# A change to a kernel

A Trainium2 kernel in Tile for eight cores. Each change is traced through the code before it is run; then its result is given, and at the end why.

## The inputs

From the reference program:

~~~python
kernel_name = 'mk_audio_tower_d1_tok_audfeat1024_r4_675259'
~~~

The reference program's inputs, by name, type and shape, before any split over the cores:

~~~text
x: bfloat16 [8, 750, 256]
L0_tok_W: bfloat16 [256, 768]
L0_tok_b: bfloat16 [256]
L0_attn_Wk: bfloat16 [256, 256]
L0_attn_Wq: bfloat16 [256, 256]
L0_attn_Wv: bfloat16 [256, 256]
L0_attn_Wp: bfloat16 [256, 256]
L0_attn_bp: bfloat16 [256]
L0_ffn_w1: bfloat16 [4, 256, 1024]
L0_ffn_b1: bfloat16 [4, 1024]
L0_ffn_w2: bfloat16 [4, 1024, 256]
L0_ffn_b2: bfloat16 [4, 256]
L0_ffn_wr: bfloat16 [256, 4]
L0_ffn_br: bfloat16 [4]
~~~

## The kernel

This version passes the check below.

~~~python
import numpy as np
import ml_dtypes
import concourse.bass as bass
import concourse.tile as tile
from concourse import mybir
BF = mybir.dt.bfloat16
F32 = mybir.dt.float32
ACT = mybir.ActivationFunctionType
ALU = mybir.AluOpType
AX = mybir.AxisListType
ENG = mybir.EngineType
T = 744
TS = [128, 128, 128, 128, 128, 104]
Q0 = [0, 384]
QN = [384, 360]
EXP_SET = "natural_log_exp_and_others"
GELU_SET = "gelu_and_others"
def input_shard_spec():
    return {"x": (("core_a", "core_b", "hbm"), None, None)}
def _consts():
    ident = np.eye(128, dtype=np.float32)
    mix = np.zeros((3, 128, 128), np.float32)
    onesp = np.zeros((3, 128, 128), np.float32)
    for k in range(3):
        for a in range(4):
            for b in range(4):
                if a != b:
                    mix[k, 32 * a, 32 * b + k] = 1.0
        for b in range(4):
            onesp[k, 0:4, 32 * b + k] = 1.0
    row0 = np.zeros((128, 128), np.float32)
    row0[0, :] = 1.0
    return np.concatenate([ident, row0, *mix, *onesp], axis=1).astype(ml_dtypes.bfloat16)
def _cf():
    p = np.arange(128)
    even = ((p % 32) < 16).astype(np.float32)
    tri = np.zeros((4, 4), np.float32)
    for e in range(4):
        for j in range(e):
            tri[e, j] = 1.0
    eps = np.full((128, 1), 1e-5, np.float32)
    hm = (p[:, None] // 16 == np.arange(8)[None, :]).astype(np.float32)
    return np.concatenate(
        [even[:, None], 1 - even[:, None], np.tile(tri.reshape(1, 16), (128, 1)), eps, hm], axis=1
    ).astype(np.float32)
def kernel(tc, ins, outs):
    nc = tc.nc
    out = outs[0]
    x = ins["x"]
    V, S, G, PE = nc.vector, nc.scalar, nc.gpsimd, nc.tensor
    cdram = nc.inline_tensor(_consts(), name="kconst_bf")
    cfdram = nc.inline_tensor(_cf(), name="kconst_f")
    with (
        tc.sbuf_pool(name="per", bufs=1) as per,
        tc.sbuf_pool(name="work", bufs=2) as work,
        tc.sbuf_pool(name="pp", bufs=3) as pp,
        tc.psum_pool(name="psS", bufs=3) as psS,
        tc.psum_pool(name="psO", bufs=1) as psO,
        tc.psum_pool(name="psM", bufs=1) as psM,
    ):
        cb = per.tile([128, 8, 128], BF, name="cb")
        cf = per.tile([128, 27], F32, name="cf")
        xs = per.tile([128, 6, 256], BF, name="xs")
        tw = per.tile([128, 2, 768], BF, name="tw")
        aw = per.tile([128, 4, 2, 256], BF, name="aw")
        w1 = [per.tile([128, 2, 1024], BF, name=f"w1_{e}") for e in range(4)]
        w2 = [per.tile([128, 8, 256], BF, name=f"w2_{e}") for e in range(4)]
        b1r = per.tile([32, 128], BF, name="b1r")
        b2r = per.tile([4, 256], BF, name="b2r")
        wr = per.tile([128, 2, 4], BF, name="wr")
        bb = per.tile([128, 2, 256], BF, name="bb")
        brb = per.tile([128, 4], BF, name="brb")
        xT = [per.tile([128, 2, 512], BF, name="xTa"), per.tile([128, 2, 384], BF, name="xTb")]
        twT = per.tile([128, 6, 256], BF, name="twT")
        awT = [per.tile([128, 2, 256], BF, name=f"awT{i}") for i in range(4)]
        h = [per.tile([128, 256], F32, name=f"h{i}") for i in range(6)]
        hn = [per.tile([128, 3, 256], BF, name=f"hn{i}") for i in range(2)]
        hnT = [per.tile([128, 2, 384], BF, name=f"hnT{i}") for i in range(2)]
        qT = [per.tile([128, 2, 384], BF, name=f"qT{i}") for i in range(2)]
        kT = [per.tile([128, 2, 2, 384], BF, name=f"kT{i}") for i in range(2)]
        v1 = [per.tile([128, 3, 16, 17], BF, name=f"v1_{i}") for i in range(2)]
        b1c = per.tile([128, 32], F32, name="b1c")
        gpad = per.tile([128, 32], BF, name="gpad")
        cg = per.tile([128, 256], BF, name="cg")
        dmat = per.tile([128, 3, 256], BF, name="dmat")
        y = [per.tile([128, 3, 256], BF, name=f"y{i}") for i in range(2)]
        yT = [per.tile([128, 2, 384], BF, name=f"yT{i}") for i in range(2)]
        xnT = [per.tile([128, 2, 384], BF, name=f"xnT{i}") for i in range(2)]
        gt = [per.tile([128, 3, 4], F32, name=f"gt{i}") for i in range(2)]
        gp = [per.tile([128, 4, 32], BF, name=f"gp{i}") for i in range(2)]
        ot = [per.tile([128, 3, 256], BF, name=f"ot{i}") for i in range(2)]
        hT = [[per.tile([128, 8, 384], BF, name=f"hT{e}")] for e in range(4)]
        rcs = [per.tile([128, 2, 3, 8, 1], F32, name=f"rc{i}") for i in range(2)]
        flag = [per.tile([1, 1], mybir.dt.int32, name=f"flag{i}") for i in range(2)]
        every = per.tile([128, 8, 6, 256], BF, name="every")
        nc.sync.dma_start(xs[:, 0:4, :], x[0, 0:512, :].rearrange("(t p) d -> p t d", p=128))
        nc.scalar.dma_start(tw[:], ins["L0_tok_W"][:, :].rearrange("(c p) d -> p c d", p=128))
        nc.sync.dma_start(cb[:, 0:2, :], cdram[:, 0:256].rearrange("p (k c) -> p k c", c=128))
        for i, n in ((0, "Wq"), (1, "Wk"), (2, "Wv"), (3, "Wp")):
            eng = nc.scalar if i % 2 == 0 else nc.sync
            eng.dma_start(aw[:, i, :, :], ins["L0_attn_" + n][:, :].rearrange("(c p) d -> p c d", p=128))
        V.memset(bb[:], 0.0)
        G.dma_start(cf[:], cfdram[:, :])
        nc.sync.dma_start(bb[0:1, 0, :], ins["L0_tok_b"][:].unsqueeze(0))
        nc.sync.dma_start(xs[:, 4, :], x[0, 512:640, :])
        nc.sync.dma_start(xs[0:110, 5, :], x[0, 640:750, :])
        nc.sync.dma_start(bb[0:1, 1, :], ins["L0_attn_bp"][:].unsqueeze(0))
        nc.sync.dma_start(b1r[:], ins["L0_ffn_b1"][:, :].rearrange("e (m p) -> (e m) p", p=128))
        nc.sync.dma_start(wr[:], ins["L0_ffn_wr"][:, :].rearrange("(c p) e -> p c e", p=128))
        nc.sync.dma_start(brb[:], ins["L0_ffn_br"][:].unsqueeze(0).broadcast_to([128, 4]))
        for e in range(4):
            nc.sync.dma_start(w1[e][:], ins["L0_ffn_w1"][e, :, :].rearrange("(c p) h -> p c h", p=128))
        nc.sync.dma_start(b2r[:], ins["L0_ffn_b2"][:, :])
        nc.sync.dma_start(cb[:, 2:8, :], cdram[:, 256:1024].rearrange("p (k c) -> p k c", c=128))
        for e in range(4):
            nc.sync.dma_start(w2[e][:], ins["L0_ffn_w2"][e, :, :].rearrange("(m p) d -> p m d", p=128))
        ident = cb[:, 0, :]
        row0 = cb[:, 1, :]
        onesc = per.tile([128, 1], BF, name="onesc")
        V.memset(onesc[:], 1.0)
        V.memset(v1[0][:, :, :, 16:17], 1.0)
        V.memset(v1[1][:, :, :, 16:17], 1.0)
        G.memset(cg[:], 0.0)
        G.memset(gp[0][:], 0.0)
        G.memset(gp[1][:], 0.0)
        G.memset(ot[1][:, 2, :], 0.0)
        V.memset(rcs[0][:], 1.0)
        V.memset(rcs[1][:], 1.0)
        man = tc.manual_schedule(engines={ENG.PE, ENG.Activation})
        man.__enter__()
        S.preload_act_table_set(EXP_SET)
        def big(dt=F32, n=512):
            return psS.tile([128, 2, n], dt, name="S", tag="S")
        def misc(shape, dt=F32):
            return psM.tile(shape, dt, name="m", tag="m")
        def xpose_x(g):
            tl = range(0, 4) if g == 0 else range(4, 6)
            p = big(BF, 1024)
            for c in range(2):
                for k, i in enumerate(tl):
                    n = 128 if i < 5 else 110
                    PE.transpose(p[:, c, k * 128:k * 128 + n], xs[0:n, i, c * 128:(c + 1) * 128], ident[0:n, 0:n])
            w = 512 if g == 0 else 238
            if g == 0:
                V.tensor_copy(xT[0][:, 0, :], p[:, 0, 0:w])
                S.copy(xT[0][:, 1, :], p[:, 1, 0:w])
            else:
                V.tensor_copy(xT[1][:, :, 0:128], xT[0][:, :, 384:512])
                V.tensor_copy(xT[1][:, :, 128:128 + w], p[:, :, 0:w])
        def xpose_tw():
            p = big(BF, 1024)
            for o in range(2):
                for k in range(6):
                    PE.transpose(p[:, o, k * 128:(k + 1) * 128], tw[:, o, k * 128:(k + 1) * 128], ident)
            V.tensor_copy(twT[:, :, 0:128], p[:, 0, 0:768].rearrange("p (k o) -> p k o", k=6))
            S.copy(twT[:, :, 128:256], p[:, 1, 0:768].rearrange("p (k o) -> p k o", k=6))
        def xpose_aw(w0, e0, e1):
            p = big(BF, 1024)
            for m in range(2):
                for o in range(2):
                    for c in range(2):
                        PE.transpose(p[:, m, (c * 2 + o) * 128:(c * 2 + o + 1) * 128], aw[:, w0 + m, o, c * 128:(c + 1) * 128], ident)
            for m, e in ((0, e0), (1, e1)):
                dst, src = awT[w0 + m][:].rearrange("p c q -> p (c q)"), p[:, m, 0:512]
                if e == "v":
                    V.tensor_copy(dst, src)
                else:
                    S.copy(dst, src)
        def conv(hf, w):
            p = [psS.tile([128, 4, 256], F32, name="S", tag="S")]
            st = work.tile([128, 3, 6], F32, name="st")
            mv = work.tile([128, 3, 2], F32, name="mv")
            rs = work.tile([128, 3], F32, name="rs")
            if hf == 1:
                V.memset(mv[:], 1.0)
            for k in range(3):
                n = TS[3 * hf + k]
                pk = p[0][0:n, k, :]
                PE.matmul(pk, row0[:, 0:n], bb[:, 0, :], start=True, stop=False)
                for j in range(3):
                    for c in range(2):
                        t0 = k * 128 + 3 * j
                        PE.matmul(pk, xT[hf][:, c, t0:t0 + n], twT[:, j * 2 + c, :], start=False, stop=(j == 2 and c == 1))
                V.bn_stats(st[0:n, k, :], pk)
                V.bn_aggr(mv[0:n, k, :], st[0:n, k, :])
            S.activation(rs[:], mv[:, :, 1], ACT.Ln, bias=cf[:, 18:19])
            S.activation(rs[:], rs[:], ACT.Exp, scale=-0.5)
            for k in range(3):
                n = TS[3 * hf + k]
                V.tensor_scalar(hn[hf][0:n, k, :], p[0][0:n, k, :], mv[0:n, k, 0:1], rs[0:n, k:k + 1], op0=ALU.subtract, op1=ALU.mult)
            for k in range(3):
                n = TS[3 * hf + k]
                if hf == 0:
                    S.copy(h[k][:], p[0][:, k, :])
                else:
                    V.tensor_copy(h[3 + k][0:n, :], p[0][0:n, k, :])
        def xpose(dst, src, hf, psum):
            for c in range(2):
                for k in range(3):
                    n = TS[3 * hf + k]
                    PE.transpose(psum[:, c, k * 128:k * 128 + n], src[0:n, k, c * 128:(c + 1) * 128], ident[0:n, 0:n])
            V.tensor_copy(dst[:, :, 0:QN[hf]], psum[:, :, 0:QN[hf]])
        def qk(hf):
            n = QN[hf]
            for hg in range(2):
                p = big()
                for w in range(2):
                    for c in range(2):
                        PE.matmul(p[:, w, 0:n], awT[w][:, c, hg * 128:(hg + 1) * 128], hnT[hf][:, c, 0:n], start=(c == 0), stop=(c == 1))
                if hf == 0:
                    S.copy(qT[hf][:, hg, 0:n], p[:, 0, 0:n])
                    V.tensor_scalar(kT[hf][:, hg, 0, 0:n], p[:, 1, 0:n], cf[:, 0:1], None, op0=ALU.mult)
                    S.activation(kT[hf][:, hg, 1, 0:n], p[:, 1, 0:n], ACT.Copy, scale=cf[:, 1:2])
                else:
                    V.tensor_copy(qT[hf][:, hg, 0:n], p[:, 0, 0:n])
                    V.tensor_scalar(kT[hf][:, hg, 0, 0:n], p[:, 1, 0:n], cf[:, 0:1], None, op0=ALU.mult)
                    V.tensor_scalar(kT[hf][:, hg, 1, 0:n], p[:, 1, 0:n], cf[:, 1:2], None, op0=ALU.mult)
        def vproj(hf):
            p = psS.tile([128, 4, 256], F32, name="S", tag="S")
            for k in range(3):
                n = TS[3 * hf + k]
                for c in range(2):
                    PE.matmul(p[0:n, k, :], hnT[hf][:, c, k * 128:k * 128 + n], awT[2][:, c, :], start=(c == 0), stop=(c == 1))
                V.tensor_copy(v1[hf][0:n, k, :, 0:16], p[0:n, k, :].rearrange("p (h d) -> p h d", h=16))
        UNITS = [
            [[(0, 0, 384)], [(1, 128, 256), (2, 256, 128)]],
            [[(0, 0, 360)], [(1, 0, 360)], [(2, 0, 360)], [(3, 0, 360)], [(4, 128, 232), (5, 256, 104)]],
        ]
        po_t = {}
        def unit_qk(hf, hg, pr, u):
            par, s0 = pr // 2, 2 * (pr % 2)
            st = big()
            for a in range(2):
                off = 0
                for (kt, qo, n) in UNITS[hf][u]:
                    sp, kn = 32 * (s0 + a), TS[kt]
                    PE.matmul(
                        st[0:kn, a, off:off + n],
                        kT[kt // 3][sp:sp + 32, hg, par, (kt % 3) * 128:(kt % 3) * 128 + kn],
                        qT[hf][sp:sp + 32, hg, qo:qo + n],
                        start=True, stop=True, tile_position=(sp, 0), skip_group_check=True,
                    )
                    off += n
            return st
        def unit_exp(hf, u, st, P):
            off = 0
            for (kt, qo, n) in UNITS[hf][u]:
                kn = TS[kt]
                S.activation(P[0:kn, :, kt, qo:qo + n], st[0:kn, :, off:off + n], ACT.Exp, scale=0.25)
                off += n
                if kt >= 3 * hf:
                    G.affine_select(
                        P[0:kn, :, kt, qo:qo + kn], P[0:kn, :, kt, qo:qo + kn],
                        pattern=[[0, 2], [1, kn]], compare_op=ALU.is_ge, fill=0.0, base=0, channel_multiplier=-1,
                    )
        def av(hf, hg, pr, P):
            par, s0 = pr // 2, 2 * (pr % 2)
            if (hf, hg) not in po_t:
                po_t[hf, hg] = psO.tile([128, 3, 136], F32, name="po", tag="po")
            po = po_t[hf, hg]
            for a in range(2):
                hl = 2 * (s0 + a) + par
                for qt in range(3):
                    g = hf * 3 + qt
                    n = TS[g]
                    for kt in range(g + 1):
                        kn = TS[kt]
                        PE.matmul(
                            po[0:n, qt, hl * 17:hl * 17 + 17],
                            P[0:kn, a, kt, qt * 128:qt * 128 + n],
                            v1[kt // 3][0:kn, kt % 3, hg * 8 + hl, :],
                            start=(kt == 0), stop=(kt == g), skip_group_check=True,
                        )
        def norm(hf, hg):
            po = po_t[hf, hg]
            pv = po[:].rearrange("p t (h d) -> p t h d", d=17)
            rc = rcs[hf][:, hg]
            for (a, b, n) in ([(0, 3, 128)] if hf == 0 else [(0, 2, 128), (2, 3, 104)]):
                V.reciprocal(rc[0:n, a:b], pv[0:n, a:b, :, 16:17])
                V.tensor_tensor(
                    y[hf][0:n, a:b, hg * 128:(hg + 1) * 128].rearrange("p t (h d) -> p t h d", d=16),
                    pv[0:n, a:b, :, 0:16], rc[0:n, a:b].broadcast_to([n, b - a, 8, 16]), op=ALU.mult)
        def check(hf):
            r = rcs[hf][:].rearrange("p a b c d -> p (a b c d)")
            mm = work.tile([128, 2], F32, name="mm")
            ok = work.tile([128, 2], F32, name="ok")
            bad = work.tile([128, 1], BF, name="bad")
            V.tensor_reduce(mm[:, 0:1], r, axis=AX.X, op=ALU.max)
            V.tensor_reduce(mm[:, 1:2], r, axis=AX.X, op=ALU.min)
            V.tensor_scalar(ok[:, 0:1], mm[:, 0:1], 1e20, None, op0=ALU.is_le)
            V.tensor_scalar(ok[:, 1:2], mm[:, 1:2], 1e-30, ok[:, 0:1], op0=ALU.is_ge, op1=ALU.mult)
            V.tensor_scalar(bad[:], ok[:, 1:2], -1.0, 1.0, op0=ALU.mult, op1=ALU.add)
            pf = misc([1, 1])
            PE.matmul(pf[:], bad[:], onesc[:], start=True, stop=True)
            V.tensor_copy(flag[hf][:], pf[:])
        def safe_attention(hf):
            wk = [min(384, T - 384 * b) for b in range(hf + 1)]
            with tc.For_i(0, 8, 1) as hl:
                for hg in range(2):
                    qm = work.tile([128, 384], BF, name="qm")
                    V.tensor_scalar(qm[:], qT[hf][:, hg, :], cf[:, bass.ds(hl + 19, 1)], None, op0=ALU.mult)
                    for qt in range(3):
                        g = 3 * hf + qt
                        n = TS[g]
                        st = big()
                        for b in range(hf + 1):
                            w = min(wk[b], 128 * (g + 1) - 384 * b)
                            for par in range(2):
                                PE.matmul(st[0:n, b, 0:w], qm[:, qt * 128:qt * 128 + n], kT[b][:, hg, par, 0:w],
                                          start=(par == 0), stop=(par == 1))
                        nk = min(T, 128 * (g + 1))
                        sc = work.tile([128, 768], F32, name="sc")
                        for b in range(hf + 1):
                            w = min(wk[b], nk - 384 * b)
                            V.tensor_copy(sc[0:n, 384 * b:384 * b + w], st[0:n, b, 0:w])
                        G.affine_select(sc[0:n, 128 * g:128 * g + n], sc[0:n, 128 * g:128 * g + n], pattern=[[-1, n]],
                                        compare_op=ALU.is_ge, fill=-3e38, base=0, channel_multiplier=1)
                        mx = work.tile([128, 1], F32, name="mx")
                        V.tensor_reduce(mx[0:n], sc[0:n, 0:nk], axis=AX.X, op=ALU.max)
                        V.tensor_scalar(sc[0:n, 0:nk], sc[0:n, 0:nk], mx[0:n], None, op0=ALU.subtract)
                        pq = work.tile([128, 768], BF, name="pq")
                        S.activation(pq[0:n, 0:nk], sc[0:n, 0:nk], ACT.Exp, scale=0.25)
                        pt = psS.tile([128, 8, 128], BF, name="S", tag="S")
                        for kt in range(g + 1):
                            kn = TS[kt]
                            PE.transpose(pt[0:kn, kt, 0:n], pq[0:n, 128 * kt:128 * kt + kn], ident[0:n, 0:n])
                        ptb = work.tile([128, 6, 128], BF, name="ptb")
                        if g == 5:
                            V.tensor_copy(ptb[:, 0:5, 0:n], pt[:, 0:5, 0:n])
                            V.tensor_copy(ptb[0:104, 5, 0:n], pt[0:104, 5, 0:n])
                        else:
                            V.tensor_copy(ptb[:, 0:g + 1, 0:n], pt[:, 0:g + 1, 0:n])
                        po = psO.tile([128, 17], F32, name="po", tag="po")
                        for kt in range(g + 1):
                            kn = TS[kt]
                            PE.matmul(po[0:n, :], ptb[0:kn, kt, 0:n], v1[kt // 3][0:kn, kt % 3, bass.ds(hl + 8 * hg, 1), :].rearrange("p h d -> p (h d)"), start=(kt == 0), stop=(kt == g))
                        rq = work.tile([128, 1], F32, name="rq")
                        V.reciprocal(rq[0:n], po[0:n, 16:17])
                        V.tensor_scalar(y[hf][0:n, qt, bass.ds(hl * 16 + 128 * hg, 16)], po[0:n, 0:16], rq[0:n], None, op0=ALU.mult)
        def guard(hf):
            nonlocal man
            man.__exit__(None, None, None)
            rv = nc.values_load(flag[hf][:], min_val=0, max_val=128)
            with tc.If(rv != 0, preferred_fallthrough_block=False):
                safe_attention(hf)
            man = tc.manual_schedule(engines={ENG.PE, ENG.Activation})
            man.__enter__()
        def proj(hf):
            pt = misc([128, 2, 384], BF)
            xpose(yT[hf], y[hf], hf, pt)
            st = work.tile([128, 3, 6], F32, name="st")
            mv = work.tile([128, 3, 2], F32, name="mv")
            rs = work.tile([128, 3], F32, name="rs")
            if hf == 1:
                V.memset(mv[:], 1.0)
            p = psS.tile([128, 4, 256], F32, name="S", tag="S")
            for k in range(3):
                i = 3 * hf + k
                n = TS[i]
                PE.matmul(p[0:n, k, :], row0[:, 0:n], bb[:, 1, :], start=True, stop=False)
                for c in range(2):
                    PE.matmul(p[0:n, k, :], yT[hf][:, c, k * 128:k * 128 + n], awT[3][:, c, :], start=False, stop=(c == 1))
                V.tensor_tensor(h[i][0:n, :], p[0:n, k, :], h[i][0:n, :], op=ALU.add)
                V.bn_stats(st[0:n, k, :], h[i][0:n, :])
                V.bn_aggr(mv[0:n, k, :], st[0:n, k, :])
            S.activation(rs[:], mv[:, :, 1], ACT.Ln, bias=cf[:, 18:19])
            S.activation(rs[:], rs[:], ACT.Exp, scale=-0.5)
            xn = work.tile([128, 3, 256], BF, name="xn")
            for k in range(3):
                i = 3 * hf + k
                n = TS[i]
                V.tensor_scalar(xn[0:n, k, :], h[i][0:n, :], mv[0:n, k, 0:1], rs[0:n, k:k + 1], op0=ALU.subtract, op1=ALU.mult)
            return xn
        def xn_xpose(hf, xn):
            pt = misc([128, 2, 384], BF)
            xpose(xnT[hf], xn, hf, pt)
        def router(hf):
            lg = work.tile([128, 3, 4], F32, name="lg")
            if hf == 1:
                V.memset(lg[:], 0.0)
            pl = misc([128, 3, 4])
            for k in range(3):
                n = TS[3 * hf + k]
                for c in range(2):
                    PE.matmul(pl[0:n, k, :], xnT[hf][:, c, k * 128:k * 128 + n], wr[:, c, :], start=(c == 0), stop=(c == 1))
            for (a, b, n) in ([(0, 3, 128)] if hf == 0 else [(0, 2, 128), (2, 3, 104)]):
                V.tensor_tensor(lg[0:n, a:b, :], pl[0:n, a:b, :], brb[0:n].unsqueeze(1).broadcast_to([n, b - a, 4]), op=ALU.add)
            cmp = work.tile([128, 3, 4, 4], F32, name="cmp")
            eq = work.tile([128, 3, 4, 4], F32, name="eq")
            sel = work.tile([128, 3, 4], F32, name="sel")
            sm = work.tile([128, 3, 1], F32, name="sm")
            sl_ = work.tile([128, 3, 4], F32, name="sl_")
            lj = lg[:].unsqueeze(2).broadcast_to([128, 3, 4, 4])
            le = lg[:].unsqueeze(3).broadcast_to([128, 3, 4, 4])
            tri = cf[:, 2:18].rearrange("p (a b) -> p a b", a=4).unsqueeze(1).broadcast_to([128, 3, 4, 4])
            V.tensor_tensor(cmp[:], lj, le, op=ALU.is_gt)
            V.tensor_tensor(eq[:], lj, le, op=ALU.is_equal)
            V.tensor_tensor(eq[:], eq[:], tri, op=ALU.mult)
            V.tensor_tensor(cmp[:], cmp[:], eq[:], op=ALU.add)
            V.tensor_reduce(sel[:], cmp[:], axis=AX.X, op=ALU.add)
            V.tensor_scalar(sel[:], sel[:], 1.5, None, op0=ALU.is_lt)
            V.tensor_tensor(sl_[:], sel[:], lg[:], op=ALU.mult)
            V.tensor_reduce(sm[:], sl_[:], axis=AX.X, op=ALU.add)
            V.scalar_tensor_tensor(lg[:], lg[:], 2.0, sm[:].broadcast_to([128, 3, 4]), op0=ALU.mult, op1=ALU.subtract)
            return lg, sel
        def gates(hf, lg, sel):
            th = work.tile([128, 3, 4], F32, name="th")
            S.activation(th[:], lg[:], ACT.Tanh, scale=0.5)
            V.tensor_scalar(th[:], th[:], 0.5, 0.5, op0=ALU.mult, op1=ALU.add)
            V.tensor_tensor(gt[hf][:], th[:], sel[:], op=ALU.mult)
            V.tensor_copy(gp[hf][:, :, 0:3], gt[hf][:].rearrange("p t e -> p e t"))
        def base(hf):
            p = misc([128, 128], BF)
            PE.transpose(p[:], gp[hf][:].rearrange("p a b -> p (a b)"), ident)
            gT = work.tile([128, 128], BF, name="gT")
            V.tensor_copy(gT[:], p[:])
            for k in range(3):
                n = TS[3 * hf + k]
                p2 = misc([128, 256])
                PE.matmul(p2[:], gT[:], dmat[:, k, :], start=True, stop=True)
                V.tensor_tensor(h[3 * hf + k][0:n, :], p2[0:n, :], h[3 * hf + k][0:n, :], op=ALU.add)
        def expert_consts():
            pc = misc([128, 256])
            for e in range(4):
                for m in range(8):
                    PE.matmul(pc[32 * e:32 * e + 1, :], gpad[:, e * 8 + m:e * 8 + m + 1], w2[e][:, m, :], start=(m == 0), stop=(m == 7), tile_position=(0, 32 * e))
            for e in range(4):
                V.tensor_copy(cg[32 * e:32 * e + 1, :], pc[32 * e:32 * e + 1, :])
            for k in range(3):
                pd = misc([128, 256])
                PE.matmul(pd[:], cb[:, 2 + k, :], cg[:], start=True, stop=False)
                PE.matmul(pd[:], cb[0:4, 5 + k, :], b2r[:], start=False, stop=True)
                V.tensor_copy(dmat[:, k, :], pd[:])
        def b1prep():
            pb = misc([128, 32], BF)
            PE.transpose(pb[:], b1r[:], ident[0:32, 0:32])
            V.tensor_copy(b1c[:], pb[:])
        def ffn1(hf, e, mp):
            qn = QN[hf]
            p = big()
            for a in range(2):
                m = 2 * mp + a
                for c in range(2):
                    PE.matmul(p[:, a, 0:qn], w1[e][:, c, m * 128:(m + 1) * 128], xnT[hf][:, c, 0:qn], start=(c == 0), stop=(c == 1))
            for a in range(2):
                m = 2 * mp + a
                S.activation(hT[e][0][:, m, 0:qn], p[:, a, 0:qn], ACT.Gelu, bias=b1c[:, e * 8 + m:e * 8 + m + 1])
        def ffn2(hf, e, k, alt=False):
            i = 3 * hf + k
            n = TS[i]
            p = psO.tile([128, 256], F32, name="po", tag="po") if alt else misc([128, 256])
            for m in range(8):
                PE.matmul(p[0:n, :], hT[e][0][:, m, k * 128:k * 128 + n], w2[e][:, m, :], start=(m == 0), stop=(m == 7))
            o = h[i][0:n, :] if e < 3 else ot[hf][0:n, k, :]
            V.scalar_tensor_tensor(o, p[0:n, :], gt[hf][0:n, k, e:e + 1], h[i][0:n, :], op0=ALU.mult, op1=ALU.add)
        xpose_x(0)
        xpose_tw()
        xpose_aw(0, "v", "s")
        conv(0, None)
        xpose_aw(2, "s", "s")
        pt = big(BF, 1024)
        xpose(hnT[0], hn[0], 0, pt)
        qk(0)
        vproj(0)
        fillers = []
        def fill(n=1):
            for _ in range(n):
                if fillers:
                    fillers.pop(0)()
        pend = []
        def flush():
            while pend:
                pend.pop(0)()
        def attn_block(hf, hg, d, nfill):
            prs = (2 * d, 2 * d + 1)
            nkt = 3 * hf + 3
            Ps = [pp.tile([128, 2, nkt, 384], BF, name="P", tag="P") for _ in prs]
            for u in range(len(UNITS[hf])):
                sts = [unit_qk(hf, hg, pr, u) for pr in prs]
                for st, P in zip(sts, Ps):
                    unit_exp(hf, u, st, P)
                if u == 0:
                    flush()
                fill(nfill)
            for pr, P in zip(prs, Ps):
                pend.append(lambda hf=hf, hg=hg, pr=pr, P=P: av(hf, hg, pr, P))
            if d == 1:
                pend.append(lambda hf=hf, hg=hg: norm(hf, hg))
        fillers += [lambda: xpose_x(1), lambda: conv(1, None), lambda: xpose(hnT[1], hn[1], 1, big(BF, 1024)),
                    lambda: qk(1), lambda: vproj(1), b1prep]
        for hg in range(2):
            for d in range(2):
                attn_block(0, hg, d, 1)
        pend.append(lambda: check(0))
        fill(99)
        state = {}
        def f_proj(hf):
            state["xn"] = proj(hf)
        def f_router(hf):
            state["r"] = router(hf)
        attn_block(1, 0, 0, 1)
        guard(0)
        fillers += [lambda: f_proj(0), lambda: xn_xpose(0, state["xn"]), lambda: f_router(0)]
        fill(99)
        S.preload_act_table_set(GELU_SET)
        S.activation(gpad[:], b1c[:], ACT.Gelu)
        gates(0, *state["r"])
        for e in range(4):
            for mp in range(4):
                ffn1(0, e, mp)
        S.preload_act_table_set(EXP_SET)
        fillers += [expert_consts, lambda: base(0)]
        fillers += [lambda e=e, k=k: ffn2(0, e, k) for e in range(4) for k in range(3)]
        attn_block(1, 0, 1, 1)
        attn_block(1, 1, 0, 1)
        attn_block(1, 1, 1, 1)
        flush()
        check(1)
        fill(99)
        guard(1)
        f_proj(1)
        xn_xpose(1, state["xn"])
        S.preload_act_table_set(GELU_SET)
        for mp in range(4):
            ffn1(1, 0, mp)
            if mp == 0:
                f_router(1)
        gates(1, *state["r"])
        base(1)
        for e in range(1, 4):
            for mp in range(4):
                ffn1(1, e, mp)
                if mp < 3:
                    ffn2(1, e - 1, mp, alt=mp % 2 == 0)
        for k in range(3):
            ffn2(1, 3, k, alt=k % 2 == 0)
        man.__exit__(None, None, None)
        with tc.collective(replica_groups=[list(range(8))], shared_outs=[every[:]], sems=2) as cc:
            for hf in range(2):
                inc = cc.remote_dma_broadcast_einops(
                    every[:, :, 3 * hf:3 * hf + 3, :].rearrange("p r t d -> p r (t d)"),
                    ot[hf][:].rearrange("p t d -> p (t d)"),
                    remote_sem=cc.sems[hf], repeat="R p c -> S p R c")
                cc.wait_inc(cc.sems[hf], inc, acquire=[every[:]])
        for i in range(6):
            n = TS[i]
            nc.sync.dma_start(out[:, i * 128:i * 128 + n, :].rearrange("r p d -> p r d"), every[0:n, :, i, :])
~~~

## The check

Each version is built for the chip and then run in the instruction-level simulator with its race detector on. The run must end, and the outputs must be finite and agree with the reference within bounds. A version can fail by a data race, a semaphore race, a deadlock, NaN or inf, wrong values, a read of memory that it has not written, or a refusal by the build. The simulator fills memory that was never written with NaN and refuses most reads of bytes that still belong to an earlier tile. Tile gives a tile its slot at its first write; tiles of one tag take their slots in the order in which the code first writes them, while other ready work may be reordered; a deadlock over slots is found when the kernel is built. The race detector takes semaphore waits and drains, with what follows from them, as order. Queue order serves between TensorE's matmuls and transposes, except in the row-tile case below; on another engine it does not order a compute instruction's write after an earlier compute instruction's read, whatever the distance. It also counts as data races, when nothing orders them, two engines on one PSUM bank and 32-partition quadrant, reads included; two matmuls from different row tiles of one tiling mode into one bank and quadrant; and two Pool instructions in which different Q7 cores both read or both write the same 16 partitions, the cores being counted from each operand's start partition. A wait on an engine's compute instruction covers its earlier compute instructions. Most reads of SBUF or PSUM bytes last written under another tensor's name are refused, padding included.

## Change 1, to the kernel above

~~~diff
--- before.py
+++ after.py
@@ -298,7 +298,7 @@
             with tc.For_i(0, 8, 1) as hl:
                 for hg in range(2):
                     qm = work.tile([128, 384], BF, name="qm")
-                    V.tensor_scalar(qm[:], qT[hf][:, hg, :], cf[:, bass.ds(hl + 19, 1)], None, op0=ALU.mult)
+                    V.tensor_scalar(qm[:, 0:QN[hf]], qT[hf][:, hg, 0:QN[hf]], cf[:, bass.ds(hl + 19, 1)], None, op0=ALU.mult)
                     for qt in range(3):
                         g = 3 * hf + qt
                         n = TS[g]
@@ -341,7 +341,7 @@
             nonlocal man
             man.__exit__(None, None, None)
             rv = nc.values_load(flag[hf][:], min_val=0, max_val=128)
-            with tc.If(rv != 0, preferred_fallthrough_block=False):
+            with tc.If(rv < 1000, preferred_fallthrough_block=False):
                 safe_attention(hf)
             man = tc.manual_schedule(engines={ENG.PE, ENG.Activation})
             man.__enter__()
~~~

### Trace

1. The diff, in order.
   - Hunk 1: the masked query copy in `safe_attention` now covers `qm[:, 0:QN[hf]]` from `qT[hf][:, hg, 0:QN[hf]]`. That is 384 columns for hf=0 and 360 for hf=1. It touches `qm` (work pool, 2 slots), `qT` and `cf`.
   - Hunk 2: the `tc.If` condition goes from `rv != 0` to `rv < 1000`. It touches the branch only. The body uses psS tag S, psO tag po, and work tags qm, sc, mx, pq, ptb, rq.

2. What does hunk 2 select? `values_load(... min_val=0, max_val=128)` gives rv in 0..128, so the condition always holds. Both `guard(0)` and `guard(1)` now run the fallback, overwriting `y[hf]` before `proj(hf)`. The body was already built in the passing version, so its shapes, slots and dynamic slices have been through the build. What is new is its execution.

3. Are all columns of `qT[1]` written? `qk(1)` writes `qT[hf][:, hg, 0:n]` with n=360, so 360..383 never are. The new source range ends at 360. PE reads `qm[:, qt*128:qt*128+n]`: 0..127, 128..255, then 256..359 with n=104. Every column read is written. Hunk 1 closes this one.

4. Keys and scores.
   - hf=0: wk=[384]; g=0,1,2 gives w=128,256,384, all within `kT[0]`.
   - hf=1: wk=[384,360]; b=0 always has w=384, and b=1 has 128, 256, min(360,384)=360. `kT[1]` is written 0..359.
   - The copy into `sc` uses nk=512,640,744, giving the same widths 128, 256, 360. No unwritten PSUM column is read, and `sc[0:n, 0:nk]` is full.

5. PSUM: st is [128,2,512] fp32, two banks, with b=0 and b=1 in separate banks. Each opens with `start=(par == 0)` and closes at par 1, so neither clear touches the other's bits; the Trainium skill's PSUM page limits the clear to one bank. psS takes 6 banks, psO 1, psM 1, so 8 in all. The Vector copies out of PSUM get semaphores from Tile.

6. Is the head selection right? `cf` column 19+hl is `p // 16 == hl`, and hl=7 reaches column 26 of 27. The two parities of `kT` are complementary masks, so the accumulated product is the full key restricted to 16 partitions. The fast path has hl = 2*(s0+a)+par on partitions 32*(s0+a)+16*par, the same 16*hl. `v1` takes hl+8*hg, at most 15. The `y` column starts at hl*16+128*hg, at most 240, ending at 256. These agree with `norm`.

7. Mask and softmax. `pattern=[[-1, n]]` with `channel_multiplier=1` keeps p - i >= 0, causal with queries on partitions. The fast path keeps i - p >= 0 with keys on partitions, the same relation. Filled values become about -3e38 - mx, finite for ordinary scores; times 0.25 the exponent gives 0. The row max is subtracted, so the denominator is at least about 1. No NaN arises.

8. Transposes and `ptb`. For g=5, `pt[:, 0:5, 0:104]` has 128 rows written, and kt=5 has 104 rows, copied as `ptb[0:104, 5, 0:n]`. The matmul reads `ptb[0:kn, ...]` and `v1[...][0:kn, ...]` with kn=104 there. For g=0..4 all kn and n are 128. `pt` is 2048 bytes, one bank, and 104 is even, so transpose pairs stay whole words.

9. Could other live state be disturbed? At `guard(0)`, `flush()` inside `attn_block(1,0,0,1)` has run `av(0,1,..)`, `norm(0,1)` and `check(0)`. The pending `av(1,0,..)` has not opened its po tile. Before `guard(1)`, `flush()` and `fill(99)` empty everything. `po` in psO is therefore free each time.

10. Activation tables: before both guards the latest preload is EXP_SET; the Gelu phase for hf=0 lies between them and ends with `S.preload_act_table_set(EXP_SET)`. The fallback's Exp finds its set.

11. Races: is the second trip of `For_i` ordered against the first on `sc` or `y`? Its default back edge is a drain with all-engine barriers, and inside a trip Tile supplies the semaphores. The Pool selects all start at partition 0, so each core keeps its own 16 partitions. Two-input Vector quadrants do not differ.

12. Weighing. The forced branch recomputes the same attention, more safely. The riskiest access was columns 360..383 of `qT[1]`, closed by `qT[hf][:, hg, 0:QN[hf]]`. Left over is how the dynamic loop inside the If behaves when run, for which no printed line shows a fault. The forecast is a pass.

Verdict before the run: it passes the check (chance of passing: 83 in 100).

### Result

The version passed the check.

## Why change 1 passed

A near version read memory that it had not written, or went out of bounds:

~~~text
concourse.bass_interp.WorkerFailure: Worker process crashed during simulation: 8 (exit code 1)
Worker 8 raised RuntimeError: Attempt to read data for sbuf tensor qT1_148 (id: 42) accessed memory that's partially uninitialized
~~~

From that version to this one:

~~~diff
--- before.py
+++ after.py
@@ -299,5 +299,5 @@
                 for hg in range(2):
                     qm = work.tile([128, 384], BF, name="qm")
-                    V.tensor_scalar(qm[:], qT[hf][:, hg, :], cf[:, bass.ds(hl + 19, 1)], None, op0=ALU.mult)
+                    V.tensor_scalar(qm[:, 0:QN[hf]], qT[hf][:, hg, 0:QN[hf]], cf[:, bass.ds(hl + 19, 1)], None, op0=ALU.mult)
                     for qt in range(3):
                         g = 3 * hf + qt
~~~

`rv < 1000` holds for every value allowed by `min_val=0, max_val=128`, so this version executes `safe_attention` for both halves. In the passing kernel the same full-width copy stood inside `tc.If(rv != 0, ...)`; the condition kept it from running as long as `flag` was zero.

The break point is the tail of `qT[1]`. Tile `qT1` is 384 columns wide, but `qk(1)` writes `qT[hf][:, hg, 0:n]` with n = `QN[1]` = 360. Columns 360 to 383 of each `hg` half are never written. The near version reads `qT[hf][:, hg, :]`, and its message names `qT1_148` as "partially uninitialized", which is that tail.

Here the read is `qT[hf][:, hg, 0:QN[hf]]`, exactly the written range. `qm` is then read in slices 0 to 127, 128 to 255 and 256 to 359 (n = `TS[5]` = 104), so the shorter write leaves no read uncovered. `kT[1]` is also read only to column 359, through `wk` = [384, 360].

The deciding rule, that memory never written may as a rule not be read, comes from the check and the message. The simulator pass does not settle what a chip would do.

The trace in hindsight. The forecast was right. Step 3 decided it, with step 2 establishing that the branch runs. Recounted: 360 columns written and read, slices ending at 359, score widths 128, 256 and 360 for the second key block, `cf` column 26 of 27, `y` ending at 256, and 6 + 1 + 1 = 8 PSUM banks. The result settles step 12's open doubt for the simulator: the dynamic loop inside the If runs without a reported fault. Step 11 rested on Tile's generated semaphores, which are not printed.

To carry over. When a change makes a rarely taken branch execute, compare every full-width read in it with the ragged range that its producer writes, here 360 of 384 columns, and follow any narrowed copy to its last reader.
